# A change to a kernel

A Trainium2 kernel in raw Bass. Each change is traced through the code before it is run; then its result is given, and at the end why.

## The inputs

From the reference program:

~~~python
kernel_name = 'mk_gnn_preln_d2_gnn_r8_844b83'
~~~

The reference program's inputs, by name, type and shape:

~~~text
x: float32 [6250, 512]
src: int32 [100000]
dst: int32 [100000]
edge_attr_8: float32 [100000, 8]
L0_gnn_W: float32 [512, 512]
L0_gnn_b: float32 [512]
L0_gnn_w_att_src: float32 [8, 64]
L0_gnn_w_att_dst: float32 [8, 64]
L1_gnn_W_self: float32 [512, 512]
L1_gnn_W_neigh: float32 [512, 512]
L1_gnn_bias: float32 [512]
L1_gnn_gamma: float32 [512]
L1_gnn_beta: float32 [512]
~~~

## The kernel

This version passes the check below. Parts that the changes do not touch are left out, as marked.

~~~python
import concourse.bass as bass
from concourse import mybir
from contextlib import ExitStack
F32 = mybir.dt.float32
F32R = mybir.dt.float32r
BF16 = mybir.dt.bfloat16
I32 = mybir.dt.int32
ALU = mybir.AluOpType
ACT = mybir.ActivationFunctionType
AX = mybir.AxisListType
N_NODES, N_EDGES, DIM, HEADS = 6250, 100000, 512, 8
HEAD_DIM = DIM // HEADS
P = 128
KC = DIM // P
NT = -(-N_NODES // P)
LAST_ROWS = N_NODES - (NT - 1) * P
CHUNKS = P // HEADS
TILES = -(-N_EDGES // (P * CHUNKS)) * CHUNKS
TPC = TILES // CHUNKS
CHUNK = TPC * P
PAIRS = TILES // 2
LAST_PAIR = (N_EDGES - 1) // (2 * P)
ROWS = TILES // 8
ROW_EDGES = 8 * P
FULL_ROWS = N_EDGES // ROW_EDGES
REST = N_EDGES - FULL_ROWS * ROW_EDGES
FULL_TILES = N_EDGES // P
BUCKETS = NT + 1
PAD_DST = 8000
BIG = 1e38
EPS = 1e-5
SLOPE = 0.2
RING = 8
WEIGHED, WORK = 5, 3
AHEAD = 2
GW = 2 * DIM
EW = HEADS + 1
COUNT_STEPS, PLACE_STEPS = 8, 17
CODE = 512
def wait(eng, sem, value):
    if not (isinstance(value, int) and value <= 0):
        eng.wait_ge(sem, value)
def ring(buf, u, depth, width):
    return buf[:, bass.ds((u % depth) * width, width)]
def gnn_kernel(nc, x, src, dst, dist, w0t, b0, att_src, att_dst, wst, wnt, bias, gamma, beta, out):
    h_tab = nc.dram_tensor("h_tab", (NT * P, DIM), F32).ap()
    es_tab = nc.dram_tensor("es_tab", (NT * P, HEADS), F32).ap()
    x1_tab = nc.dram_tensor("x1_tab", (NT * P, DIM), F32).ap()
    h1_tab = nc.dram_tensor("h1_tab", (NT * P, DIM), F32).ap()
    dst_tab = nc.dram_tensor("dst_tab", (TILES * P, 1), I32).ap()
    src_tab = nc.dram_tensor("src_tab", (TILES * P, 1), I32).ap()
    dist_tab = nc.dram_tensor("dist_tab", (TILES * P, HEADS), F32).ap()
    ctx = ExitStack()
    with ctx:
        def sb(name, shape, dt=F32):
            return ctx.enter_context(nc.sbuf_tensor(name, shape, dt))
        def sem(name):
            return ctx.enter_context(nc.semaphore(name))
# ... lines 59 to 61 left out
        iota_f = sb("iota_f", [P, P])
        first_i = sb("first_i", [P, NT + 1], I32)
        first_f = sb("first_f", [P, NT + 1])
# ... lines 65 to 73 left out
        dst_e = sb("dst_e", [P, TILES])
# ... lines 75 to 80 left out
        hn = [sb(f"hn{k}", [P, DIM]) for k in range(2)]
# ... lines 82 to 92 left out
        rdeg = sb("rdeg", [P, NT])
# ... lines 94 to 97 left out
        bnd_f = sb("bnd_f", [1, 64])
        code_f = sb("code_f", [1, 64])
        code = sb("code", [1, 64], I32)
        iod = [sb(f"iod{k}", [P, P]) for k in range(2)]
        oh_b = sb("oh_b", [P, 2 * P], BF16)
        ohT_b = sb("ohT_b", [P, 2 * P], BF16)
        red = sb("red", [P, 2 * HEADS])
        oh_first = [sb(f"oh_first{t}", [P, P]) for t in range(2)]
        oh_rest = [sb(f"oh_rest{t}", [P, P]) for t in range(2)]
        ohr_first = [sb(f"ohr_first{t}", [P, P], F32R) for t in range(2)]
        ohr_rest = [sb(f"ohr_rest{t}", [P, P], F32R) for t in range(2)]
# ... lines 109 to 118 left out
        r9 = [sb(f"r9{k}", [P, EW]) for k in range(2)]
        rr = [sb(f"rr{k}", [P, EW]) for k in range(2)]
        with nc.sbuf_tensor("edf", [P, 2 * CHUNK], F32) as edf:
            pass
        with nc.sbuf_tensor("msg", [P, WEIGHED * GW], F32) as msg:
# ... lines 124 to 129 left out
        ps = [ctx.enter_context(nc.psum_tensor(f"bank{b}", [P, 512], F32)) for b in range(8)]
# ... lines 131 to 163 left out
        st_in = [sem(f"st_in{k}") for k in range(2)]
        eg_in = [sem(f"eg_in{k}") for k in range(2)]
        es_mv = [sem(f"es_mv{k}") for k in range(2)]
        d_iod = sem("d_iod"); d_oh = sem("d_oh"); d_tr = sem("d_tr"); d_cp = sem("d_cp"); d_mm = sem("d_mm")
        d_red = sem("d_red"); d_add = sem("d_add"); d_zero = sem("d_zero")
        t_tr = sem("t_tr"); t_cp = sem("t_cp"); t_x = sem("t_x"); t_v = sem("t_v"); t_pe = sem("t_pe")
        t_bt = sem("t_bt"); t_z = sem("t_z"); t_e = sem("t_e"); t_ex = sem("t_ex"); t_co = sem("t_co")
        g_in = [sem(f"g_in{k}") for k in range(RING)]
        in0 = sem("in0"); idx0 = sem("idx0"); msg0 = sem("msg0"); iod0 = sem("iod0")
        hot_f0 = sem("hot_f0"); hot_a0 = sem("hot_a0"); hot_b0 = sem("hot_b0")
        done_f0 = sem("done_f0"); done_a0 = sem("done_a0"); done_b0 = sem("done_b0")
        xl = [sem(f"xl{k}") for k in range(2)]
        x1_out = [sem(f"x1_out{k}") for k in range(2)]
        h1_out = [sem(f"h1_out{k}") for k in range(2)]
        f_r9 = sem("f_r9"); f_rr = sem("f_rr"); f_w = sem("f_w"); f_x1 = sem("f_x1"); f_st = sem("f_st")
        f_mv = sem("f_mv"); f_sd = sem("f_sd"); f_rs = sem("f_rs"); f_nm = sem("f_nm"); f_h1 = sem("f_h1")
        in1 = sem("in1"); idx1 = sem("idx1"); hi1 = sem("hi1"); lo1 = sem("lo1"); iod1 = sem("iod1")
        hot_f1 = sem("hot_f1"); hot_a1 = sem("hot_a1"); hot_b1 = sem("hot_b1")
        done_f1 = sem("done_f1"); done_a1 = sem("done_a1"); done_b1 = sem("done_b1")
        hl = [sem(f"hl{k}") for k in range(2)]
# ... lines 184 to 196 left out
        def part_of_coef(first, n):
            return coef[:, first:first + n]
# ... lines 199 to 211 left out
        def disorder(eng):
            eng.wait_ge(o_flag, 1)
            c = eng.value_load(flag[0:1, 0:1], min_val=0, max_val=N_EDGES)
            return eng.snap(c)
        def sort_tiles(eng, body):
            body(0, P)
            with eng.Fori(1, FULL_TILES) as t:
                body(t, P)
            body(FULL_TILES, N_EDGES - FULL_TILES * P)
        def bounds(eng, d):
            c = eng.value_load(code[0:1, bass.ds(d, 1)], min_val=0, max_val=LAST_PAIR * CODE + LAST_PAIR)
            lo = nc.s_assert_within(c // CODE, 0, LAST_PAIR, skip_runtime_bounds_check_because="a count of pairs")
            hi = nc.s_assert_within(c % CODE, 0, LAST_PAIR, skip_runtime_bounds_check_because="a count of pairs")
            return eng.snap(lo), eng.snap(hi)
        def rest_of(eng, lo, hi, body):
            with eng.If(lo < hi):
                with eng.Fori(lo + 1, hi + 1) as u:
                    body(u)
                eng.nop()
            eng.nop()
        def second_then_rest(eng, lo, hi, second, between, body, after=None, last=None):
            second_pair = nc.s_assert_within(lo + 1, 1, LAST_PAIR, skip_runtime_bounds_check_because="lo < hi")
            with eng.If(lo < hi):
                second(second_pair)
                eng.nop()
            between()
            with eng.If(lo < hi):
                if after:
                    after(second_pair)
                with eng.If(lo + 1 < hi):
                    with eng.Fori(lo + 2, hi + 1) as u:
                        body(u)
                    eng.nop()
                if last:
                    last(hi)
                eng.nop()
            eng.nop()
        def node_tiles(eng, body, peeled=2):
            for d in range(peeled):
                body(d, d % 2)
            with eng.Fori(peeled // 2, NT // 2 - 1) as j:
                body(2 * j, 0)
                body(2 * j + 1, 1)
            for d in range(NT - 3, NT):
                body(d, d % 2)
        def tiles_by_two(eng, body):
            body(0, 0, 0)
            body(1, 1, 0)
            with eng.Fori(1, NT // 2) as j:
                body(2 * j, 0, j)
                body(2 * j + 1, 1, j)
            body(NT - 1, 0, NT // 2)
        def from_tile(d, first):
            return not isinstance(d, int) or d >= first
        def in_tiles(d):
            return not isinstance(d, int) or 0 <= d < NT
        def tile_done(eng, d, lo, done_f, done_b):
            eng.wait_ge(done_f, d)
            eng.wait_ge(done_b, lo + WORK)
        def slot_free(eng, firsts, u, done_f, done_b):
            wait(eng, done_f, firsts)
            wait(eng, done_b, u)
        @block.sync
        def _(sp):
            def edge_rows(part, of, width, signal, skip=0):
                n, rest = FULL_ROWS * ROW_EDGES * width, REST * width - skip
                sp.dma_start(part[0:FULL_ROWS, :],
                             of[skip:n + skip].rearrange("(r e) -> r e", r=FULL_ROWS)).then_inc(signal, 16)
                sp.dma_start(part[FULL_ROWS:FULL_ROWS + 1, 0:rest],
                             of[n + skip:n + skip + rest].rearrange("(r e) -> r e", r=1)).then_inc(signal, 16)
            sp.wait_ge(padded, 5)
            edge_rows(dst_c, dst, 1, o_in)
# ... lines 284 to 288 left out
            def edge_loads(dst, src, dist):
                edge_rows(src_c, src, 1, s_ec)
                edge_rows(dist_c, dist.rearrange("e h -> (e h)"), HEADS, s_dist)
                for row, of in ((row_b0, b0), (row_as, att_src), (row_ad, att_dst)):
                    load_row(row, of, s_row)
                for c in range(CHUNKS):
                    n = min(CHUNK, N_EDGES - c * CHUNK)
                    sp.dma_start(dst_s[c * HEADS:(c + 1) * HEADS, 0:n],
                                 dst[c * CHUNK:c * CHUNK + n].rearrange("(a n) -> a n", a=1)
                                 .to_broadcast([HEADS, n])).then_inc(s_ds, 16)
            def load_row(row, of, signal):
                sp.dma_start(row[:, :], of.rearrange("(a n) -> a n", a=1).to_broadcast([P, DIM])).then_inc(signal, 16)
            def column(of, t, n):
                return of[bass.ds(t * P, n)].rearrange("(p a) -> p a", a=1)
            def feed_count(t, n):
                sp.wait_ge(c_v[0], COUNT_STEPS * t + 1)
                sp.dma_start(dst_col[0:n, :], column(dst, t, n)).then_inc(c_in[0], 16)
            def feed_place(t, n):
                for q in range(3):
                    wait(sp, c_o[q], 16 * t)
                sp.wait_ge(c_v[1], PLACE_STEPS * t + 1)
                sp.dma_start(dst_col[0:n, :], column(dst, t, n)).then_inc(c_in[1], 16)
                sp.dma_start(src_col[0:n, :], column(src, t, n)).then_inc(c_src, 16)
                sp.dma_start(dist_col[0:n, :], dist[bass.ds(t * P, n), :]).then_inc(c_dist, 16)
# ... lines 313 to 327 left out
            def store(i, k):
                sp.wait_ge(a_h, i + 1)
                sp.dma_start(h_tab[bass.ds(i * P, P), :], ho[k][:, :]).then_inc(h_out[k], 16)
                sp.wait_ge(a_es, i + 1)
                sp.dma_start(es_tab[bass.ds(i * P, P), :], es_st[k][:, :]).then_inc(es_out[k], 16)
            def load(i, k, n=P):
                sp.wait_ge(a_h0, i - 1)
                sp.dma_start(xt[k][0:n, :], x[bass.ds(i * P, n), :]).then_inc(x_in[k], 16)
# ... lines 336 to 345 left out
            def hand(j, k):
                sp.dma_start(st_i[k][:, :], src_g[:, bass.ds(j * CHUNKS, CHUNKS)]).then_inc(st_in[k], 16)
            def move(j, k, n):
                sp.wait_ge(eg_in[k], 16 * CHUNKS * (n + 1))
                sp.dma_start(es_all[:, bass.ds(j * P, P)], es_r[k][:, :]).then_inc(es_mv[k], 16)
# ... lines 351 to 392 left out
            def place(t, n):
                pool.wait_ge(c_v[1], PLACE_STEPS * (t + 1))
                pool.wait_ge(c_src, 16 * (t + 1))
                pool.wait_ge(c_dist, 16 * (t + 1))
                pool.sem_inc(p_go, 1)
                for q, (tab, col) in enumerate(((dst_tab, dst_col), (src_tab, src_col), (dist_tab, dist_col))):
                    pool.indirect_dma_start(tab, bass.IndirectOffsetOnAxis(ap=place_i, axis=0), col,
                                            None).then_inc(c_o[q], 16)
# ... lines 401 to 404 left out
            def products(i, k, n):
                pool.wait_ge(a_h, i + 1)
                wait(pool, a_es, i - 1)
                pool.tensor_tensor(ms[k][:, :], ho[k][:, :], row_as[:, :], ALU.mult).then_inc(a_ms, 1)
                wait(pool, a_ed, i - 1)
                pool.tensor_tensor(md[k][:, :], ho[k][:, :], row_ad[:, :], ALU.mult).then_inc(a_md, 1)
# ... lines 411 to 413 left out
            def group(k, n):
                pool.wait_ge(st_in[k], 16 * (n + 1))
                wait(pool, es_mv[k], 16 * n)
                pool.sem_inc(p_go, 1)
                for c in range(CHUNKS):
                    pool.indirect_dma_start(
                        es_r[k][:, c * HEADS:(c + 1) * HEADS], None, es_tab,
                        bass.IndirectOffsetOnAxis(ap=st_i[k][:, c:c + 1], axis=0)).then_inc(eg_in[k], 16)
# ... lines 422 to 428 left out
                def pair(i, m):
                    u, k = RING * i + m, m % RING
                    pool.wait_ge(idx_ready, u + 1)
                    wait(pool, used, u + 1 - RING)
                    pool.sem_inc(p_go, 1)
                    for t in range(2):
                        pool.indirect_dma_start(
                            g_ring[:, k * GW + t * DIM:k * GW + (t + 1) * DIM], None, table,
                            bass.IndirectOffsetOnAxis(ap=idx_ring[:, 2 * m + t:2 * m + t + 1], axis=0)
                        ).then_inc(landed[k], 16)
# ... lines 439 to 450 left out
        def _(act):
            def normalise(i, k, n):
                act.wait_ge(a_mv, i + 1)
                act.activation(sd[k][:, :], mv[k][:, 1:2], ACT.Sqrt, bias=eps_c[:, :]).then_inc(a_sd, 1)
                act.wait_ge(a_nm, i + 1)
                wait(act, a_tr, i - 1)
                act.activation(hn[k][:, :], xt[k][:, :], ACT.Relu, bias=nm[k][:, :],
                               scale=rs[k][:, :]).then_inc(a_h0, 1)
                act.wait_ge(a_tr, i + 1)
                wait(act, a_mm, i - 1)
                act.copy(hT[k][:, :], ps[k][:, :]).then_inc(a_hT, 1)
            act.wait_ge(k_cf, 1)
            tiles_by_two(act, normalise)
            def step_d(d, u):
                s = d + u
                act.wait_ge(d_tr, s + 2)
                act.wait_ge(d_mm, s + 1)
                act.copy(ohT_b[:, :], ps[2][:, 0:P].bitcast(BF16)).then_inc(d_cp, 1)
            def tile_d(d, k):
                lo, hi = bounds(act, d)
                step_d(d, lo)
                rest_of(act, lo, hi, lambda u: step_d(d, u))
# ... lines 473 to 480 left out
            act.activation(ex3[:, :, 0:HEADS], ex3[:, :, 0:HEADS], ACT.Exp).then_inc(t_ex, 1)
            def stage(u, ready):
                act.copy(idx_ring[:, bass.ds((u % RING) * 2, 2)], src_e[:, bass.ds(2 * u, 2)]).then_inc(ready, 1)
            for u in range(RING):
                stage(u, idx0)
            for k in range(2):
                act.dma_start(xt[k][:, :], x[k * P:(k + 1) * P, :]).then_inc(xl[k], 16)
            def new_pair0(u):
                act.wait_ge(in0, u + 1)
                stage(u + RING, idx0)
            def normalise0(d, k):
                act.wait_ge(f_rr, d + 1)
                wait(act, x1_out[k], 8 * (d - k))
                for h in range(HEADS):
                    cols = slice(h * HEAD_DIM, (h + 1) * HEAD_DIM)
                    last = act.activation(hn[k][:, cols], ps[k][:, cols], ACT.Copy, scale=rr[k][:, h:h + 1])
                last.then_inc(f_w, 1)
            def flush0(d, k):
                act.wait_ge(f_mv, d + 1)
                act.activation(sd[k][:, :], mv[k][:, 1:2], ACT.Sqrt, bias=eps_c[:, :]).then_inc(f_sd, 1)
                act.wait_ge(f_nm, d + 1)
                wait(act, h1_out[k], 8 * (d - k))
                act.activation(ho[k][:, :], hn[k][:, :], ACT.Relu, bias=nm[k][:, :],
                               scale=rs[k][:, :]).then_inc(f_h1, 1)
                act.dma_start(x1_tab[bass.ds(d * P, P), :], hn[k][:, :]).then_inc(x1_out[k], 16)
                act.wait_ge(f_h1, d + 1)
                act.dma_start(h1_tab[bass.ds(d * P, P), :], ho[k][:, :]).then_inc(h1_out[k], 16)
            def tile0(d, k):
                lo, hi = bounds(act, d)
                if from_tile(d, 2):
                    flush0(d - 2, k)
                    n = LAST_ROWS if isinstance(d, int) and d == NT - 1 else P
                    act.dma_start(xt[k][0:n, :], x[bass.ds(d * P, n), :]).then_inc(xl[k], 16)
                if from_tile(d, 1):
                    normalise0(d - 1, 1 - k)
                rest_of(act, lo, hi, lambda u: new_pair0(u + 1))
            new_pair0(0)
            new_pair0(1)
            node_tiles(act, tile0, 4)
            flush0(NT - 2, 1)
            normalise0(NT - 1, 0)
            flush0(NT - 1, 0)
            act.wait_ge(in0, PAIRS)
            for u in range(RING):
                stage(u, idx1)
            for k in range(2):
                act.wait_ge(x1_out[k], 16 * ((NT + 1 - k) // 2))
            for k in range(2):
                act.wait_ge(h1_out[k], 16 * ((NT + 1 - k) // 2))
            def load_tile(d, k):
                act.dma_start(ho[k][:, :], h1_tab[bass.ds(d * P, P), :]).then_inc(hl[k], 16)
            def load_x1(d, k):
                act.dma_start(xt[k][:, :], x1_tab[bass.ds(d * P, P), :]).then_inc(x1l[k], 16)
            def split(u):
                act.wait_ge(in1, u + 1)
                act.activation(ring(hi_r, u, WORK, GW), ring(g_ring, u, RING, GW), ACT.Copy).then_inc(hi1, 1)
                stage(u + RING, idx1)
            def new_pair1(d, u):
                slot_free(act, d + 1, u, done_f1, done_b1)
                split(u)
            def transposed1(d, k):
                act.wait_ge(m_htr, d + 1)
                wait(act, m_self, d - 1)
                act.copy(hT[k][:, :], ps[4][:, :]).then_inc(m_hT, 1)
                act.wait_ge(m_mtr, d + 1)
                wait(act, m_y, d - 1)
                act.copy(mT[k][:, :], ps[5][:, :]).then_inc(m_mT, 1)
            def mean1(d, k, lo):
                tile_done(act, d + 1, lo, done_f1, done_b1)
                wait(act, m_mtr, d - 1)
                act.activation(hn[k][:, :], ps[k][:, :], ACT.Copy, scale=rdeg[:, bass.ds(d, 1)]).then_inc(m_mn, 1)
            def sqrt1(d, k):
                act.wait_ge(n_mv, d + 1)
                act.activation(sd[k][:, :], mv[k][:, 1:2], ACT.Sqrt, bias=eps_c[:, :]).then_inc(n_sd, 1)
            def normalise1(d, k):
                act.wait_ge(n_nm, d + 1)
                wait(act, y_out[k], 8 * (d - k))
                act.activation(yo[k][:, :], ps[6 + k][:, :], ACT.Identity, bias=nm[k][:, :],
                               scale=rs[k][:, :]).then_inc(n_yn, 1)
            def store1(d, k, n=P):
                act.wait_ge(n_o, d + 1)
                act.dma_start(out[bass.ds(d * P, n), :], yo[k][0:n, :]).then_inc(y_out[k], 16)
            def load_h1(d, k):
                act.dma_start(ho[k][:, :], h1_tab[bass.ds(d * P, P), :]).then_inc(hl[k], 16)
            def load_x1(d, k):
                act.dma_start(xt[k][:, :], x1_tab[bass.ds(d * P, P), :]).then_inc(x1l[k], 16)
            def between1(d, k, lo):
                if in_tiles(d - 4):
                    normalise1(d - 4, k)
                if in_tiles(d - 2):
                    transposed1(d - 2, k)
                    if in_tiles(d):
                        load_h1(d, k)
                if in_tiles(d - 5):
                    store1(d - 5, 1 - k)
                if in_tiles(d - 3):
                    load_x1(d - 3, 1 - k)
                    sqrt1(d - 3, 1 - k)
                if in_tiles(d - 1):
                    mean1(d - 1, 1 - k, lo)
            def tile1(d, k):
                lo, hi = bounds(act, d)
                between1(d, k, lo)
                rest_of(act, lo, hi, lambda u: new_pair1(d, u + 1))
# ... lines 585 to 596 left out
        def _(pe):
# ... lines 598 to 601 left out
            def count(t, n):
                pe.wait_ge(c_v[0], COUNT_STEPS * t + 7)
                mm(ps[0][:, 0:BUCKETS], lo_hot, hi_hot, start=True, stop=True).then_inc(c_pe[0], 1)
            def look_up(t, n):
                pe.wait_ge(c_v[1], PLACE_STEPS * t + 8)
                mm(ps[0][:, 0:BUCKETS], lo_hot, hi_hot, start=True, stop=True)
                mm(ps[3][:, 0:P], ones_m, diag, start=True, stop=True)
                pe.transpose(ps[1][:, 0:P], lo_hot, ident[:, :]).then_inc(c_pe[1], 1)
                pe.wait_ge(c_v[1], PLACE_STEPS * t + 9)
                mm(ps[2][:, 0:BUCKETS], lo_hotT, table, start=True, stop=True).then_inc(c_pe[1], 1)
# ... lines 612 to 629 left out
            def project(i, k, n):
                pe.wait_ge(a_h0, i + 1)
                wait(pe, a_hT, i - 1)
                for c in range(KC):
                    last = pe.transpose(ps[k][:, c * P:(c + 1) * P], hn[k][:, c * P:(c + 1) * P], ident[:, :])
                last.then_inc(a_tr, 1)
                pe.wait_ge(a_hT, i + 1)
                wait(pe, a_hb, i - 1)
                for c in range(KC):
                    last = mm(ps[2 + k][:, :], hT[k][:, c * P:(c + 1) * P], w0[:, c * DIM:(c + 1) * DIM],
                              start=(c == 0), stop=(c == KC - 1))
                last.then_inc(a_mm, 1)
# ... lines 642 to 658 left out
            def step_d(d, u):
                s = d + u
                pe.wait_ge(d_oh, s + 1)
                pe.wait_ge(d_cp, s + 1)
                for i in range(2):
                    last = pe.transpose(ps[2][:, i * P // 2:(i + 1) * P // 2].bitcast(BF16),
                                        oh_b[:, i * P:(i + 1) * P], ident_b[:, :])
                last.then_inc(d_tr, 1)
                pe.wait_ge(d_cp, s + 2)
                pe.wait_ge(d_red, s + 1)
                for i in range(2):
                    last = mm(ps[3][:, i * 3 * HEADS:(i + 1) * 3 * HEADS], ohT_b[:, i * P:(i + 1) * P],
                              ed3[:, bass.ds(d * 3 * HEADS, 3 * HEADS)], start=True, stop=True)
                last.then_inc(d_mm, 1)
            def tile_d(d, k):
                lo, hi = bounds(pe, d)
                step_d(d, lo)
                rest_of(pe, lo, hi, lambda u: step_d(d, u))
# ... lines 677 to 701 left out
                last.then_inc(t_bt, 1)
            pe.sem_inc(done_a0, 1)
            pe.sem_inc(done_b0, WORK)
            pe.wait_ge(t_co, 2)
            def add0(k, one_hot, u, t, start):
                mm(ps[k][:, :], one_hot[:, :], msg[:, bass.ds((u % WEIGHED) * GW + t * DIM, DIM)],
                   start=start, stop=True, skip_group_check=True)
                return mm(ps[2 + k][:, 0:EW], one_hot[:, :], ex_buf[:, bass.ds((2 * u + t) * EW, EW)],
                          start=start, stop=True, skip_group_check=True)
            def first0(d, u, k):
                pe.wait_ge(msg0, u + 1)
                pe.wait_ge(hot_f0, d + 1)
                add0(k, oh_first[0], u, 0, True)
                add0(k, oh_first[1], u, 1, False).then_inc(done_f0, 1)
            def step0(u, k):
                pe.wait_ge(msg0, u + 1)
                pe.wait_ge(hot_a0, u)
                add0(k, oh_rest[0], u, 0, False).then_inc(done_a0, 1)
                pe.wait_ge(hot_b0, u)
                add0(k, oh_rest[1], u, 1, False).then_inc(done_b0, 1)
            def tile0(d, k):
                lo, hi = bounds(pe, d)
                wait(pe, f_w, d - 1)
                first0(d, lo, k)
                rest_of(pe, lo, hi, lambda u: step0(u, k))
# ... lines 727 to 730 left out
            pe.wait_ge(s_w1, 80)
            def add1(k, one_hot, u, t, start):
                for part in (hi_r, lo_r):
                    last = mm(ps[k][:, :], one_hot[:, :], part[:, bass.ds((u % WORK) * GW + t * DIM, DIM)],
                              start=start and part is hi_r, stop=True, skip_group_check=True)
                return last
            def first1(d, u, k):
                pe.wait_ge(lo1, u + 1)
                pe.wait_ge(hot_f1, d + 1)
                add1(k, ohr_first[0], u, 0, True)
                add1(k, ohr_first[1], u, 1, False).then_inc(done_f1, 1)
            def step1(u, k):
                pe.wait_ge(lo1, u + 1)
                pe.wait_ge(hot_a1, u)
                add1(k, ohr_rest[0], u, 0, False).then_inc(done_a1, 1)
                pe.wait_ge(hot_b1, u)
                add1(k, ohr_rest[1], u, 1, False).then_inc(done_b1, 1)
            def transpose1(d, k):
                pe.wait_ge(hl[k], 8 * (d - k) + 16)
                wait(pe, m_hT, d)
                for c in range(KC):
                    last = pe.transpose(ps[4][:, c * P:(c + 1) * P], ho[k][:, c * P:(c + 1) * P], ident[:, :])
                last.then_inc(m_htr, 1)
                pe.wait_ge(m_mn, d + 1)
                wait(pe, m_mT, d)
                for c in range(KC):
                    last = pe.transpose(ps[5][:, c * P:(c + 1) * P], hn[k][:, c * P:(c + 1) * P], ident[:, :])
                last.then_inc(m_mtr, 1)
            def own1(d, k):
                pe.wait_ge(m_hT, d + 1)
                wait(pe, n_yn, d - 1)
                mm(ps[6 + k][:, :], ones_r, row_bias[0:1, :], start=True, stop=False)
                for c in range(KC):
                    last = mm(ps[6 + k][:, :], hT[k][:, c * P:(c + 1) * P], ws[:, c * DIM:(c + 1) * DIM],
                              start=False, stop=False)
                last.then_inc(m_self, 1)
            def neighbours1(d, k):
                pe.wait_ge(m_mT, d + 1)
                for c in range(KC):
                    last = mm(ps[6 + k][:, :], mT[k][:, c * P:(c + 1) * P], wn[:, c * DIM:(c + 1) * DIM],
                              start=False, stop=(c == KC - 1))
                last.then_inc(m_y, 1)
            def tile1(d, k):
                lo, hi = bounds(pe, d)
                wait(pe, m_mn, d - 1)
                first1(d, lo, k)
                if in_tiles(d - 2):
                    own1(d - 2, k)
                def between():
                    if in_tiles(d - 2):
                        neighbours1(d - 2, k)
                    if in_tiles(d - 1):
                        transpose1(d - 1, 1 - k)
                second_then_rest(pe, lo, hi, lambda u: step1(u, k), between, lambda u: step1(u, k))
# ... lines 785 to 791 left out
        def _(dve):
# ... lines 793 to 813 left out
                def step(ins):
                    done[0] += 1
                    ins.then_inc(c_v[q], 1)
                    dve.wait_ge(c_v[q], per_tile * t + done[0])
# ... lines 818 to 831 left out
            def count(t, n):
                step = one_hots(0, t, n, COUNT_STEPS)
                dve.wait_ge(c_pe[0], t + 1)
                step(tt(table, table, ps[0][:, 0:BUCKETS], ALU.add))
# ... lines 836 to 883 left out
            def stats(src_t, k, s_st, s_mv, d):
                dve.bn_stats(st[k][:, :], src_t).then_inc(s_st, 1)
                dve.wait_ge(s_st, d + 1)
                dve.sem_inc(v_go, 1)
                dve.bn_aggr(mv[k][:, :], st[k][:, :]).then_inc(s_mv, 1)
            def scale_and_shift(k, s_mv, s_sd, s_rs, s_nm, d):
                dve.wait_ge(s_sd, d + 1)
                dve.reciprocal(rs[k][:, :], sd[k][:, :]).then_inc(s_rs, 1)
                dve.wait_ge(s_rs, d + 1)
                stt(nm[k][:, :], mv[k][:, 0:1], -1.0, rs[k][:, :], ALU.mult, ALU.mult).then_inc(s_nm, 1)
            def norm_stats(i, k, n):
                dve.wait_ge(x_in[k], 16 * (n + 1))
                stats(xt[k][:, :], k, a_st, a_mv, i)
                wait(dve, a_h0, i - 1)
                scale_and_shift(k, a_mv, a_sd, a_rs, a_nm, i)
            def head_terms(i, k, n):
                dve.wait_ge(a_mm, i + 1)
                wait(dve, h_out[k], 16 * n)
                wait(dve, a_md, i - 1)
                tt(ho[k][:, :], ps[2 + k][:, :], row_b0[:, :], ALU.add).then_inc(a_hb, 1)
                dve.wait_ge(a_hb, i + 1)
                stt(ho[k][:, :], ho[k][:, :], SLOPE, ho[k][:, :], ALU.mult, ALU.max).then_inc(a_h, 1)
            def head_sums(i, k, n):
                dve.wait_ge(a_ms, i + 1)
                wait(dve, es_out[k], 16 * n)
                dve.tensor_reduce(es_st[k][:, :], ms[k][:, :].rearrange("p (h e) -> p h e", h=HEADS), AX.X,
                                  ALU.add).then_inc(a_es, 1)
                dve.wait_ge(a_md, i + 1)
                dve.tensor_reduce(ed_n[:, bass.ds(i * HEADS, HEADS)],
                                  md[k][:, :].rearrange("p (h e) -> p h e", h=HEADS), AX.X, ALU.add).then_inc(a_ed, 1)
# ... lines 914 to 940 left out
            dve.wait_ge(b_row, 1)
            stt(code_f[:, 0:63], bnd_f[:, 0:63], float(CODE), bnd_f[:, 1:64], ALU.mult, ALU.add).then_inc(b_row, 1)
            dve.wait_ge(b_row, 2)
            copy(code[:, 0:63], code_f[:, 0:63]).then_inc(b_code, 1)
# ... lines 945 to 957 left out
            dve.wait_ge(s_ds, 16 * CHUNKS)
            tt(same[:, 1:CHUNK], dst_s[:, 1:CHUNK], dst_s[:, 0:CHUNK - 1], ALU.is_equal).then_inc(e_same, 1)
            copy(ends[:, 2:3], dst_s[:, 0:1])
            copy(ends[:, 3:4], dst_s[:, CHUNK - 1:CHUNK]).then_inc(e_same, 1)
            dve.wait_ge(e_same, 1)
            ts(same[:, 1:CHUNK], same[:, 1:CHUNK], 2 * BIG, -BIG, ALU.mult, ALU.add).then_inc(e_same, 1)
            dve.memset(same[:, 0:1], BIG)
            dve.memset(same[:, CHUNK:CHUNK + 1], BIG)
            dve.wait_ge(e_tr, 20)
            dve.memset(ed_e, 0.0).then_inc(d_zero, 1)
            dve.memset(ex3[:, :, HEADS:EW], 1.0)
            dve.memset(coef[:, TILES * HEADS:], 0.0)
            def new_iod(d, k, signal):
                ts(iod[k][:, :], iota_f[:, :], first_f[:, bass.ds(d, 1)], None, ALU.add).then_inc(signal, 1)
            def hot_d(d, u, k):
                dve.wait_ge(d_tr, d + u + 1)
                ts(oh_b[:, 0:P], iod[k][:, :], dst_e[:, bass.ds(2 * u, 1)], None, ALU.is_equal)
                ts(oh_b[:, P:2 * P], iod[k][:, :], dst_e[:, bass.ds(2 * u + 1, 1)], None, ALU.is_equal).then_inc(d_oh, 1)
            def add_d(s, u):
                dve.wait_ge(d_mm, s + 2)
                wait(dve, d_add, s)
                dve.tensor_reduce(red[:, :].rearrange("p (i h) -> p i h", i=2),
                                  ps[3][:, 0:6 * HEADS].rearrange("p (i q h) -> p i h q", i=2, q=3), AX.X,
                                  ALU.add).then_inc(d_red, 1)
                dve.wait_ge(d_red, s + 2)
                o = ed_e[:, bass.ds(2 * u * HEADS, 2 * HEADS)]
                tt(o, o, red[:, :], ALU.add).then_inc(d_add, 1)
            def tile_d(d, k):
                lo, hi = bounds(dve, d)
                new_iod(d, k, d_iod)
                dve.wait_ge(d_iod, d + 1)
                hot_d(d, lo, k)
                if not isinstance(d, int) or d >= 1:
                    add_d(d + lo - 1, lo)
                def body(u):
                    hot_d(d, u, k)
                    add_d(d + u - 1, u - 1)
                rest_of(dve, lo, hi, body)
            dve.sem_inc(d_red, 1)
# ... lines 997 to 1000 left out
            for k in range(2):
                dve.wait_ge(es_mv[k], 16 * ((TPC + 1 - k) // 2))
            dve.wait_ge(d_add, NT + LAST_PAIR)
            by_group = "p (c j h) -> p j c h"
            tt(ex3[:, :, 0:HEADS].rearrange("p (c j) h -> p j c h", j=TPC),
               es_all.rearrange("p (j c h) -> p j c h", c=CHUNKS, h=HEADS),
               ed_e.rearrange(by_group, c=CHUNKS, h=HEADS), ALU.add).then_inc(t_x, 1)
            dve.wait_ge(t_cp, -(-TPC // 4))
            dve.wait_ge(e_same, 3)
            v = [0]
            def link(ins):
                v[0] += 1
                ins.then_inc(t_v, 1)
                dve.wait_ge(t_v, v[0])
            def forward(initial):
                return dve.tensor_tensor_scan(fwd, same[:, 0:CHUNK], scan[:, :], initial, ALU.min, ALU.max)
            def backward(o, initial):
                return dve.tensor_tensor_scan(o[:, ::-1], same[:, CHUNK:0:-1], fwd[:, ::-1], initial, ALU.min, ALU.max)
# ... lines 1019 to 1054 left out
            for g in range(0, TPC, 4):
# ... lines 1056 to 1058 left out
                tt(mx_e.rearrange(by_group, c=CHUNKS, h=HEADS)[:, sel],
                   ps[g // 4 % 2][:, 0:m * P].rearrange("p (j c h) -> p j c h", c=CHUNKS, h=HEADS),
                   ed_e.rearrange(by_group, c=CHUNKS, h=HEADS)[:, sel], ALU.add).then_inc(t_z, 1)
            dve.wait_ge(t_z, n_g4)
            link(stt(mx_e, mx_e, SLOPE, mx_e, ALU.mult, ALU.max))
# ... lines 1064 to 1067 left out
            c8 = coef[:, 0:TILES * HEADS].rearrange("p (t h) -> p t h", h=HEADS)
            dve.wait_ge(e_ev, 20)
            tt(c8, c8, e8, ALU.mult).then_inc(t_co, 1)
            dve.memset(iod[0][0:1, 0:1], 0.0).then_inc(t_co, 1)
            dve.wait_ge(t_co, 2)
            def weigh(u):
                dve.wait_ge(in0, u + 1)
                tt(ring(msg, u, WEIGHED, GW).rearrange("p (a e) -> p a e", e=HEAD_DIM),
                   ring(g_ring, u, RING, GW).rearrange("p (a e) -> p a e", e=HEAD_DIM),
                   coef[:, bass.ds(2 * u * HEADS, 2 * HEADS)].unsqueeze(2).to_broadcast([P, 2 * HEADS, HEAD_DIM]),
                   ALU.mult).then_inc(msg0, 1)
            def one_hot(buf, k, u, t):
                return ts(buf[:, :], iod[k][:, :], dst_e[:, bass.ds(2 * u + t, 1)], None, ALU.is_equal)
            def hot_first(d, u, k, bufs, ready, done, numbers):
                wait(dve, done, d)
                dve.wait_ge(numbers, d + 1)
                one_hot(bufs[0], k, u, 0)
                one_hot(bufs[1], k, u, 1).then_inc(ready, 1)
            def hot_rest(u, k, bufs, ready_a, ready_b, done_a, done_b):
                dve.wait_ge(done_a, u)
                one_hot(bufs[0], k, u, 0).then_inc(ready_a, 1)
                dve.wait_ge(done_b, u - 1 + WORK)
                one_hot(bufs[1], k, u, 1).then_inc(ready_b, 1)
            def divisors0(d, k, lo):
                tile_done(dve, d + 1, lo, done_f0, done_b0)
                ts(r9[k][:, 0:HEADS], ps[2 + k][:, 0:HEADS], 0.5, None, ALU.max)
                ts(r9[k][:, HEADS:EW], ps[2 + k][:, HEADS:EW], 1.0, None, ALU.max).then_inc(f_r9, 1)
                dve.wait_ge(f_r9, d + 1)
                wait(dve, f_w, d - 1)
                dve.reciprocal(rr[k][:, :], r9[k][:, :]).then_inc(f_rr, 1)
                dve.wait_ge(f_rr, d + 1)
                copy(rdeg[:, bass.ds(d, 1)], rr[k][:, HEADS:EW])
            def moments0(d, k):
                dve.wait_ge(f_w, d + 1)
                dve.wait_ge(xl[k], 8 * (d - k) + 16)
                tt(hn[k][:, :], hn[k][:, :], xt[k][:, :], ALU.add).then_inc(f_x1, 1)
                dve.wait_ge(f_x1, d + 1)
                stats(hn[k][:, :], k, f_st, f_mv, d)
            def shift0(d, k):
                wait(dve, f_h1, d - 1)
                scale_and_shift(k, f_mv, f_sd, f_rs, f_nm, d)
            def tile0(d, k):
                lo, hi = bounds(dve, d)
                def hots(u):
                    hot_rest(u, k, oh_rest, hot_a0, hot_b0, done_a0, done_b0)
                def between():
                    if from_tile(d, 1):
                        divisors0(d - 1, 1 - k, lo)
                    if from_tile(d, 2):
                        moments0(d - 2, k)
                        shift0(d - 2, k)
                    if in_tiles(d + 1):
                        new_iod(d + 1, 1 - k, iod0)
                        hot_first(d + 1, hi, 1 - k, oh_first, hot_f0, done_f0, iod0)
                def body(u):
                    hots(u)
                    weigh(u + AHEAD - 1)
                second_then_rest(dve, lo, hi, hots, between, body, last=lambda u: weigh(u + AHEAD))
            for u in range(AHEAD + 1):
                weigh(u)
            new_iod(0, 0, iod0)
            hot_first(0, 0, 0, oh_first, hot_f0, done_f0, iod0)
            node_tiles(dve, tile0, 4)
            moments0(NT - 2, 1)
            divisors0(NT - 1, 0, LAST_PAIR)
            shift0(NT - 2, 1)
            moments0(NT - 1, 0)
            shift0(NT - 1, 0)
            def new_pair1(u):
                dve.wait_ge(hi1, u + 1)
                tt(ring(lo_r, u, WORK, GW), ring(g_ring, u, RING, GW), ring(hi_r, u, WORK, GW).bitcast(F32),
                   ALU.subtract).then_inc(lo1, 1)
            def moments1(d, k):
                dve.wait_ge(m_y, d + 1)
                stats(ps[6 + k][:, :], k, n_st, n_mv, d)
            def final1(d, k):
                dve.wait_ge(n_yn, d + 1)
                tt(yo[k][:, :], yo[k][:, :], row_gamma[:, :], ALU.mult).then_inc(n_g, 1)
                dve.wait_ge(n_g, d + 1)
                tt(yo[k][:, :], yo[k][:, :], row_beta[:, :], ALU.add).then_inc(n_b, 1)
                dve.wait_ge(n_b, d + 1)
                dve.wait_ge(x1l[k], 8 * (d - k) + 16)
                tt(yo[k][:, :], yo[k][:, :], xt[k][:, :], ALU.add).then_inc(n_o, 1)
            def between1(d, k):
                if in_tiles(d - 3):
                    moments1(d - 3, 1 - k)
                if in_tiles(d - 4):
                    final1(d - 4, k)
                if in_tiles(d - 3):
                    scale_and_shift(1 - k, n_mv, n_sd, n_rs, n_nm, d - 3)
            def tile1(d, k):
                lo, hi = bounds(dve, d)
                def hots(u):
                    hot_rest(u, k, ohr_rest, hot_a1, hot_b1, done_a1, done_b1)
                def body(u):
                    hots(u)
                    new_pair1(u + 1)
                def between():
                    between1(d, k)
                    if in_tiles(d + 1):
                        if from_tile(d, 1):
                            tile_done(dve, d, lo, done_f1, done_b1)
                        new_iod(d + 1, 1 - k, iod1)
                        hot_first(d + 1, hi, 1 - k, ohr_first, hot_f1, done_f1, iod1)
                second_then_rest(dve, lo, hi, hots, between, body, after=lambda u: new_pair1(u + 1))
            dve.memset(ones_r, 1.0).then_inc(m_one, 1)
            for u in range(2):
                new_pair1(u)
            new_iod(0, 0, iod1)
            hot_first(0, 0, 0, ohr_first, hot_f1, done_f1, iod1)
            node_tiles(dve, tile1, 6)
            for d in range(NT, NT + 4):
                between1(d, d % 2)
def kernel(x, src, dst, edge_attr_8, L0_gnn_W, L0_gnn_b, L0_gnn_w_att_src, L0_gnn_w_att_dst,
# ... lines 1182 to 1194 left out
    args = [nc.dram_tensor(k, a.shape, mybir.dt.from_np(a.dtype), kind="ExternalInput").ap()
            for k, a in arrays.items()]
    out = nc.dram_tensor("out", (N_NODES, DIM), F32, kind="ExternalOutput").ap()
# ... lines 1198 to 1200 left out
~~~

## The check

Each version is built for the chip and then run in the instruction-level simulator with its race detector on. The run must end, and the outputs must be finite and agree with the reference within bounds. A version can fail by a data race, a semaphore race, a deadlock, NaN or inf, wrong values, a read of memory that it has not written, or a refusal by the build. The simulator fills memory that was never written with NaN and refuses most reads of bytes that still belong to an earlier tile.

## Change 1, to the kernel above

~~~diff
--- before.py
+++ after.py
@@ -98,7 +98,6 @@
         bnd_f = sb("bnd_f", [1, 64])
         code_f = sb("code_f", [1, 64])
         code = sb("code", [1, 64], I32)
-        iod = [sb(f"iod{k}", [P, P]) for k in range(2)]
         oh_b = sb("oh_b", [P, 2 * P], BF16)
         ohT_b = sb("ohT_b", [P, 2 * P], BF16)
         red = sb("red", [P, 2 * HEADS])
@@ -164,12 +163,12 @@
         st_in = [sem(f"st_in{k}") for k in range(2)]
         eg_in = [sem(f"eg_in{k}") for k in range(2)]
         es_mv = [sem(f"es_mv{k}") for k in range(2)]
-        d_iod = sem("d_iod"); d_oh = sem("d_oh"); d_tr = sem("d_tr"); d_cp = sem("d_cp"); d_mm = sem("d_mm")
+        d_oh = sem("d_oh"); d_tr = sem("d_tr"); d_cp = sem("d_cp"); d_mm = sem("d_mm")
         d_red = sem("d_red"); d_add = sem("d_add"); d_zero = sem("d_zero")
         t_tr = sem("t_tr"); t_cp = sem("t_cp"); t_x = sem("t_x"); t_v = sem("t_v"); t_pe = sem("t_pe")
         t_bt = sem("t_bt"); t_z = sem("t_z"); t_e = sem("t_e"); t_ex = sem("t_ex"); t_co = sem("t_co")
         g_in = [sem(f"g_in{k}") for k in range(RING)]
-        in0 = sem("in0"); idx0 = sem("idx0"); msg0 = sem("msg0"); iod0 = sem("iod0")
+        in0 = sem("in0"); idx0 = sem("idx0"); msg0 = sem("msg0")
         hot_f0 = sem("hot_f0"); hot_a0 = sem("hot_a0"); hot_b0 = sem("hot_b0")
         done_f0 = sem("done_f0"); done_a0 = sem("done_a0"); done_b0 = sem("done_b0")
         xl = [sem(f"xl{k}") for k in range(2)]
@@ -177,7 +176,7 @@
         h1_out = [sem(f"h1_out{k}") for k in range(2)]
         f_r9 = sem("f_r9"); f_rr = sem("f_rr"); f_w = sem("f_w"); f_x1 = sem("f_x1"); f_st = sem("f_st")
         f_mv = sem("f_mv"); f_sd = sem("f_sd"); f_rs = sem("f_rs"); f_nm = sem("f_nm"); f_h1 = sem("f_h1")
-        in1 = sem("in1"); idx1 = sem("idx1"); hi1 = sem("hi1"); lo1 = sem("lo1"); iod1 = sem("iod1")
+        in1 = sem("in1"); idx1 = sem("idx1"); hi1 = sem("hi1"); lo1 = sem("lo1")
         hot_f1 = sem("hot_f1"); hot_a1 = sem("hot_a1"); hot_b1 = sem("hot_b1")
         done_f1 = sem("done_f1"); done_a1 = sem("done_a1"); done_b1 = sem("done_b1")
         hl = [sem(f"hl{k}") for k in range(2)]
@@ -229,23 +228,26 @@
                     body(u)
                 eng.nop()
             eng.nop()
-        def second_then_rest(eng, lo, hi, second, between, body, after=None, last=None):
+        def second_then_rest(eng, lo, hi, second, between, body, after=None, end=None, last=None):
             second_pair = nc.s_assert_within(lo + 1, 1, LAST_PAIR, skip_runtime_bounds_check_because="lo < hi")
-            with eng.If(lo < hi):
-                second(second_pair)
+            def if_second(step):
+                with eng.If(lo < hi):
+                    step()
+                    eng.nop()
                 eng.nop()
+            if_second(lambda: second(second_pair))
             between()
-            with eng.If(lo < hi):
-                if after:
-                    after(second_pair)
-                with eng.If(lo + 1 < hi):
-                    with eng.Fori(lo + 2, hi + 1) as u:
-                        body(u)
-                    eng.nop()
-                if last:
-                    last(hi)
+            if after:
+                if_second(lambda: after(second_pair))
+            with eng.If(lo + 1 < hi):
+                with eng.Fori(lo + 2, hi + 1) as u:
+                    body(u)
                 eng.nop()
             eng.nop()
+            if end:
+                end()
+            if last:
+                if_second(lambda: last(hi))
         def node_tiles(eng, body, peeled=2):
             for d in range(peeled):
                 body(d, d % 2)
@@ -491,35 +493,42 @@
             def normalise0(d, k):
                 act.wait_ge(f_rr, d + 1)
                 wait(act, x1_out[k], 8 * (d - k))
+                act.copy(rdeg[:, bass.ds(d, 1)], rr[k][:, HEADS:EW])
                 for h in range(HEADS):
                     cols = slice(h * HEAD_DIM, (h + 1) * HEAD_DIM)
                     last = act.activation(hn[k][:, cols], ps[k][:, cols], ACT.Copy, scale=rr[k][:, h:h + 1])
                 last.then_inc(f_w, 1)
-            def flush0(d, k):
+            def sqrt0(d, k):
                 act.wait_ge(f_mv, d + 1)
                 act.activation(sd[k][:, :], mv[k][:, 1:2], ACT.Sqrt, bias=eps_c[:, :]).then_inc(f_sd, 1)
+                act.dma_start(x1_tab[bass.ds(d * P, P), :], hn[k][:, :]).then_inc(x1_out[k], 16)
+            def normed0(d, k):
                 act.wait_ge(f_nm, d + 1)
                 wait(act, h1_out[k], 8 * (d - k))
                 act.activation(ho[k][:, :], hn[k][:, :], ACT.Relu, bias=nm[k][:, :],
                                scale=rs[k][:, :]).then_inc(f_h1, 1)
-                act.dma_start(x1_tab[bass.ds(d * P, P), :], hn[k][:, :]).then_inc(x1_out[k], 16)
                 act.wait_ge(f_h1, d + 1)
                 act.dma_start(h1_tab[bass.ds(d * P, P), :], ho[k][:, :]).then_inc(h1_out[k], 16)
             def tile0(d, k):
                 lo, hi = bounds(act, d)
+                if from_tile(d, 3):
+                    normed0(d - 3, 1 - k)
+                if from_tile(d, 1):
+                    normalise0(d - 1, 1 - k)
                 if from_tile(d, 2):
-                    flush0(d - 2, k)
+                    sqrt0(d - 2, k)
                     n = LAST_ROWS if isinstance(d, int) and d == NT - 1 else P
                     act.dma_start(xt[k][0:n, :], x[bass.ds(d * P, n), :]).then_inc(xl[k], 16)
-                if from_tile(d, 1):
-                    normalise0(d - 1, 1 - k)
                 rest_of(act, lo, hi, lambda u: new_pair0(u + 1))
             new_pair0(0)
             new_pair0(1)
-            node_tiles(act, tile0, 4)
-            flush0(NT - 2, 1)
+            node_tiles(act, tile0, 6)
+            normed0(NT - 3, 0)
             normalise0(NT - 1, 0)
-            flush0(NT - 1, 0)
+            sqrt0(NT - 2, 1)
+            normed0(NT - 2, 1)
+            sqrt0(NT - 1, 0)
+            normed0(NT - 1, 0)
             act.wait_ge(in0, PAIRS)
             for u in range(RING):
                 stage(u, idx1)
@@ -702,7 +711,7 @@
                 last.then_inc(t_bt, 1)
             pe.sem_inc(done_a0, 1)
             pe.sem_inc(done_b0, WORK)
-            pe.wait_ge(t_co, 2)
+            pe.wait_ge(t_co, 1)
             def add0(k, one_hot, u, t, start):
                 mm(ps[k][:, :], one_hot[:, :], msg[:, bass.ds((u % WEIGHED) * GW + t * DIM, DIM)],
                    start=start, stop=True, skip_group_check=True)
@@ -967,12 +976,13 @@
             dve.memset(ed_e, 0.0).then_inc(d_zero, 1)
             dve.memset(ex3[:, :, HEADS:EW], 1.0)
             dve.memset(coef[:, TILES * HEADS:], 0.0)
-            def new_iod(d, k, signal):
-                ts(iod[k][:, :], iota_f[:, :], first_f[:, bass.ds(d, 1)], None, ALU.add).then_inc(signal, 1)
-            def hot_d(d, u, k):
+            def one_hot(o, d, u, t):
+                return ts(o, iota_f[:, :], first_f[:, bass.ds(d, 1)], dst_e[:, bass.ds(2 * u + t, 1)],
+                          ALU.add, ALU.is_equal)
+            def hot_d(d, u):
                 dve.wait_ge(d_tr, d + u + 1)
-                ts(oh_b[:, 0:P], iod[k][:, :], dst_e[:, bass.ds(2 * u, 1)], None, ALU.is_equal)
-                ts(oh_b[:, P:2 * P], iod[k][:, :], dst_e[:, bass.ds(2 * u + 1, 1)], None, ALU.is_equal).then_inc(d_oh, 1)
+                one_hot(oh_b[:, 0:P], d, u, 0)
+                one_hot(oh_b[:, P:2 * P], d, u, 1).then_inc(d_oh, 1)
             def add_d(s, u):
                 dve.wait_ge(d_mm, s + 2)
                 wait(dve, d_add, s)
@@ -984,13 +994,11 @@
                 tt(o, o, red[:, :], ALU.add).then_inc(d_add, 1)
             def tile_d(d, k):
                 lo, hi = bounds(dve, d)
-                new_iod(d, k, d_iod)
-                dve.wait_ge(d_iod, d + 1)
-                hot_d(d, lo, k)
+                hot_d(d, lo)
                 if not isinstance(d, int) or d >= 1:
                     add_d(d + lo - 1, lo)
                 def body(u):
-                    hot_d(d, u, k)
+                    hot_d(d, u)
                     add_d(d + u - 1, u - 1)
                 rest_of(dve, lo, hi, body)
             dve.sem_inc(d_red, 1)
@@ -1068,35 +1076,28 @@
             c8 = coef[:, 0:TILES * HEADS].rearrange("p (t h) -> p t h", h=HEADS)
             dve.wait_ge(e_ev, 20)
             tt(c8, c8, e8, ALU.mult).then_inc(t_co, 1)
-            dve.memset(iod[0][0:1, 0:1], 0.0).then_inc(t_co, 1)
-            dve.wait_ge(t_co, 2)
+            dve.wait_ge(t_co, 1)
             def weigh(u):
                 dve.wait_ge(in0, u + 1)
                 tt(ring(msg, u, WEIGHED, GW).rearrange("p (a e) -> p a e", e=HEAD_DIM),
                    ring(g_ring, u, RING, GW).rearrange("p (a e) -> p a e", e=HEAD_DIM),
                    coef[:, bass.ds(2 * u * HEADS, 2 * HEADS)].unsqueeze(2).to_broadcast([P, 2 * HEADS, HEAD_DIM]),
                    ALU.mult).then_inc(msg0, 1)
-            def one_hot(buf, k, u, t):
-                return ts(buf[:, :], iod[k][:, :], dst_e[:, bass.ds(2 * u + t, 1)], None, ALU.is_equal)
-            def hot_first(d, u, k, bufs, ready, done, numbers):
+            def hot_first(d, u, bufs, ready, done):
                 wait(dve, done, d)
-                dve.wait_ge(numbers, d + 1)
-                one_hot(bufs[0], k, u, 0)
-                one_hot(bufs[1], k, u, 1).then_inc(ready, 1)
-            def hot_rest(u, k, bufs, ready_a, ready_b, done_a, done_b):
+                one_hot(bufs[0][:, :], d, u, 0)
+                one_hot(bufs[1][:, :], d, u, 1).then_inc(ready, 1)
+            def hot_rest(d, u, bufs, ready_a, ready_b, done_a, done_b):
                 dve.wait_ge(done_a, u)
-                one_hot(bufs[0], k, u, 0).then_inc(ready_a, 1)
+                one_hot(bufs[0][:, :], d, u, 0).then_inc(ready_a, 1)
                 dve.wait_ge(done_b, u - 1 + WORK)
-                one_hot(bufs[1], k, u, 1).then_inc(ready_b, 1)
+                one_hot(bufs[1][:, :], d, u, 1).then_inc(ready_b, 1)
             def divisors0(d, k, lo):
                 tile_done(dve, d + 1, lo, done_f0, done_b0)
-                ts(r9[k][:, 0:HEADS], ps[2 + k][:, 0:HEADS], 0.5, None, ALU.max)
-                ts(r9[k][:, HEADS:EW], ps[2 + k][:, HEADS:EW], 1.0, None, ALU.max).then_inc(f_r9, 1)
+                ts(r9[k][:, :], ps[2 + k][:, 0:EW], 0.5, None, ALU.max).then_inc(f_r9, 1)
                 dve.wait_ge(f_r9, d + 1)
                 wait(dve, f_w, d - 1)
                 dve.reciprocal(rr[k][:, :], r9[k][:, :]).then_inc(f_rr, 1)
-                dve.wait_ge(f_rr, d + 1)
-                copy(rdeg[:, bass.ds(d, 1)], rr[k][:, HEADS:EW])
             def moments0(d, k):
                 dve.wait_ge(f_w, d + 1)
                 dve.wait_ge(xl[k], 8 * (d - k) + 16)
@@ -1109,27 +1110,27 @@
             def tile0(d, k):
                 lo, hi = bounds(dve, d)
                 def hots(u):
-                    hot_rest(u, k, oh_rest, hot_a0, hot_b0, done_a0, done_b0)
+                    hot_rest(d, u, oh_rest, hot_a0, hot_b0, done_a0, done_b0)
                 def between():
                     if from_tile(d, 1):
                         divisors0(d - 1, 1 - k, lo)
                     if from_tile(d, 2):
                         moments0(d - 2, k)
+                def end():
+                    if in_tiles(d + 1):
+                        hot_first(d + 1, hi, oh_first, hot_f0, done_f0)
+                    if from_tile(d, 2):
                         shift0(d - 2, k)
-                    if in_tiles(d + 1):
-                        new_iod(d + 1, 1 - k, iod0)
-                        hot_first(d + 1, hi, 1 - k, oh_first, hot_f0, done_f0, iod0)
                 def body(u):
                     hots(u)
                     weigh(u + AHEAD - 1)
-                second_then_rest(dve, lo, hi, hots, between, body, last=lambda u: weigh(u + AHEAD))
+                second_then_rest(dve, lo, hi, hots, between, body, end=end, last=lambda u: weigh(u + AHEAD))
             for u in range(AHEAD + 1):
                 weigh(u)
-            new_iod(0, 0, iod0)
-            hot_first(0, 0, 0, oh_first, hot_f0, done_f0, iod0)
+            hot_first(0, 0, oh_first, hot_f0, done_f0)
             node_tiles(dve, tile0, 4)
+            divisors0(NT - 1, 0, LAST_PAIR)
             moments0(NT - 2, 1)
-            divisors0(NT - 1, 0, LAST_PAIR)
             shift0(NT - 2, 1)
             moments0(NT - 1, 0)
             shift0(NT - 1, 0)
@@ -1158,23 +1159,19 @@
             def tile1(d, k):
                 lo, hi = bounds(dve, d)
                 def hots(u):
-                    hot_rest(u, k, ohr_rest, hot_a1, hot_b1, done_a1, done_b1)
+                    hot_rest(d, u, ohr_rest, hot_a1, hot_b1, done_a1, done_b1)
                 def body(u):
                     hots(u)
                     new_pair1(u + 1)
                 def between():
                     between1(d, k)
                     if in_tiles(d + 1):
-                        if from_tile(d, 1):
-                            tile_done(dve, d, lo, done_f1, done_b1)
-                        new_iod(d + 1, 1 - k, iod1)
-                        hot_first(d + 1, hi, 1 - k, ohr_first, hot_f1, done_f1, iod1)
+                        hot_first(d + 1, hi, ohr_first, hot_f1, done_f1)
                 second_then_rest(dve, lo, hi, hots, between, body, after=lambda u: new_pair1(u + 1))
             dve.memset(ones_r, 1.0).then_inc(m_one, 1)
             for u in range(2):
                 new_pair1(u)
-            new_iod(0, 0, iod1)
-            hot_first(0, 0, 0, ohr_first, hot_f1, done_f1, iod1)
+            hot_first(0, 0, ohr_first, hot_f1, done_f1)
             node_tiles(dve, tile1, 6)
             for d in range(NT, NT + 4):
                 between1(d, d % 2)
~~~

### Trace

1. The hunks in order.
   - `iod` is removed, with the semaphores `d_iod`, `iod0` and `iod1`.
   - `second_then_rest` is flattened and gains `end`.
   - ACT: `normalise0` writes `rdeg`. `flush0` splits into `sqrt0` and `normed0`. The `tile0` order, peel count 6 and tail change.
   - PE waits for `t_co` at 1 instead of 2.
   - DVE: a two-operation `one_hot` reads `iota_f`, `first_f` and `dst_e`, and feeds `oh_b`, `oh_first`, `oh_rest`, `ohr_*`. The `t_co` memset goes.
   - `divisors0` becomes one max at 0.5 and drops its `f_rr` wait and copy. In phase 0 `hot_first` and `shift0` move to `end`, and the tail is reordered. Phase 1 drops `tile_done`.

2. Is the fused one-hot legal and equal? `ts(o, iota_f, first_f[...], dst_e[...], ALU.add, ALU.is_equal)` has the argument order of `ts(same, same, 2 * BIG, -BIG, mult, add)`. Both pointer scalars are F32, so they share a dtype, as the Trainium skill's DVE page on scalar operands requires of two pointers in one instruction. The two operations give the old value without the fp32 buffer between. Outputs BF16, F32 and F32R are the old ones. Column `d+1` reaches 48 and `first_f` has 50 columns. Closed.

3. Does removing `d_iod` expose a read? The old `new_iod` already read `iota_f` and `first_f` at the same place. `dst_e` was read after `wait_ge(d_iod, d + 1)`. Its writer lies in left-out lines, so whether that wait also covered `dst_e` cannot be settled here. `hot_d` still waits `d_tr`, after `e_tr` at 20. A small doubt remains.

4. Control flow. For lo = hi both conditions are false, so only `between` and `end` run, as for the old body. For hi = lo+1: second(lo+1), `between`, `after(lo+1)`, no loop, `end`, `last(hi)`. For hi = lo+3: the loop covers lo+2 and lo+3. Weighing enters at lo+2 done; the body gives lo+3 and lo+4, last gives hi+2 = lo+5. With hi = lo+1, last gives lo+3. No pair is skipped. The ring has 5 slots: weigh(hi+2) overwrites pair hi-3. `hot_rest(hi)` waited `done_b0 >= hi+2`, which is 3 + (hi-1), so step hi-1 is finished, and hi-3 too. Closed.

5. Can phase 0 stall? Take tile 10.
   - DVE `divisors0(9)` needs `done_f0 >= 10` and `done_b0 >= lo+3`, from PE's tile 9. PE tile 9 needs `f_w >= 8`, from ACT's `normalise0(7)` in tile 8.
   - DVE `moments0(8)` needs `f_w >= 9`, from `normalise0(8)` in ACT tile 9.
   - ACT tile 10 starts with `normed0(7)`, needing `f_nm >= 8`, from `shift0(7)` at DVE tile 9's end. Then `normalise0(9)` needs `f_rr >= 10`, and `sqrt0(8)` needs `f_mv >= 9`; both come from DVE's `between`.
   - DVE `end`: `hot_first(11)` needs `done_f0 >= 11`, PE's `first0(10)`, which needs `hot_f0 >= 11` from tile 9's end, `f_w >= 9`, and `msg0 >= lo+1`, already weighed. `shift0(8)` needs `f_h1 >= 7` (`normed0(6)`, ACT tile 9) and `f_sd >= 9` (`sqrt0(8)`, ACT tile 10).
   - ACT's `new_pair0(hi+1)` of tile 9 needs `in0 >= hi+2`. The pool's `used` threshold for that pair is hi-6, far behind the weighed pairs, if `used` is `msg0` in this pass (left out).
   No cycle.

6. First and last trips. ACT tile 3: `normed0(0,0)`, whose `h1_out` wait is 0 and is skipped. Tile 5: `normed0(2,0)` waits 16. The loop starts at 6, where `normed0(3,1)` waits `8*(3-1)=16`, one odd store. At the tail NT = 49: tile 48 did `normed0(45)`, `normalise0(47)`, `sqrt0(46)`. Then `normed0(46)`; `normalise0(48)` waits `x1_out[0] >= 384`, 24 even stores 0..46, all issued. It needs `f_rr >= 49`, and DVE does `divisors0(48)` first, waiting `f_w >= 47`. `moments0(47)` needs `f_w >= 48`, done. `sqrt0(47)` then `shift0(47)`, `normed0(47)`, and `moments0(48)` with `xl[0] >= 400` = 25 loads (1 initial plus 24). Complete.

7. Do the delayed reads race? `normed0(d-3)` reads `hn[1-k]` before `normalise0(d-1)` overwrites it, and ACT waits `f_h1` in between. The x1 store now issues in `sqrt0` after `f_mv`, which follows the DVE add through `f_x1`; `x1_out` guards the next writer. `xt[k]` is reloaded after `f_mv >= d-1`, so the add has read it. `nm[k]` and `rs[k]` of tile d-2 are written after `wait(dve, f_h1, d - 3)`, and that count covers `normed0(d-4)`. `sd[k]` is rewritten after ACT saw `f_nm >= d-3`. `mv[k]` of d-2 comes after `shift0(d-4)`, at tile d-2's end, and `sqrt0(d-4)` was awaited there. The DVE shift reading `mv` waits `f_sd`, which follows `f_mv`. All closed.

8. `rdeg` on ACT: the source `rr[k][:, 8:9]` is complete at `f_rr >= d+1`. The copy precedes the activation that raises `f_w`, and ScalarE is strict FIFO by the Trainium skill's PSUM page; DVE rewrites `rr` only after `f_w`. The later `mean1` reads `rdeg` on ACT itself: `f_w`, then DVE's `f_mv`, then ACT's wait in `sqrt0` orders the write before it, for tile 48 as well. All 49 columns are written (48 in `tile0`, one in the tail). Closed.

9. Value of the divisor: `max(count, 0.5)` equals the old `max(count, 1.0)` for counts of 1 or more. For count 0 the factor is 2 instead of 1, applied to a neighbour sum of zero, hence still 0. Finite and equal.

10. The removed `f_rr` wait on DVE: `r9[k]` for d follows the reciprocal of d-2. `moments0(d-2)`, awaited before or in that chain, took `f_w >= d-1`, and ACT raised that after `f_rr >= d-1`. Is this really before `divisors0(d)`? That runs in tile d+1, and `moments0(d-2)` ran in tile d. Yes. PSUM `ps[2+k]` is rewritten by `first0(d+2)` after `f_w >= d+1`, which is after its reader, the max in `divisors0`.

11. `t_co`: the product `tt(c8, ...)` raises 1, and both visible waits ask for 1, so `coef` is written before `weigh`. The removed memset wrote only `iod`. A left-out waiter at 2 would hang; none is printed.

12. Phase 1's dropped `tile_done`: `hot_first(d+1)` waits `done_f1 >= d+1`, i.e. PE's `first1(d)`, issued after all of tile d-1; this guards `ohr_first`. The dropped wait guarded the readers of `iod`, and those were DVE instructions. `lo_r` is guarded through `hi1` by ACT's `slot_free`; `ohr_rest` by `done_a1` and `done_b1`. Phase 1 starts on DVE after `shift0(48)`, and `hi_r` writes follow ACT's `f_mv >= 49`, so all phase 0 matmuls are finished. Closed.

13. Weighing: every printed line closes. The riskiest new access is `normed0`'s late read of `hn`, `nm` and `rs`, closed by `wait(dve, f_h1, d - 1)` in `shift0` and by `normed0(d - 3, 1 - k)` standing before `normalise0(d - 1, 1 - k)`. What remains is the left-out writer of `dst_e` and any left-out use of `t_co`. The forecast is a pass.

Verdict before the run: it passes the check (chance of passing: 86 in 100).

### Result

The version passed the check.

## Why change 1 passed

A near version deadlocked:

~~~text
DeadlockException: Deadlock detected!
simulate(): machine quiescent with 6 timeline(s) still parked — deadlock:
  Core 0: SP waits for PL, PL waits for ACT, ACT waits for DVE, DVE waits for SP.
  The program has branches, so an instruction said to be still to come may never run.
  Core 0: SP is stuck at I-342 (EventSemaphore): g_in1 (Sem168) is 352 and must be >= 384. PL I-876 (DMACopy, kernel.py:437) adds 16 on each pass of its loop, and PL is stuck in that loop at I-871; 5 more instructions would add to it.
[cut]
~~~

From that version to this one (the hunks that bear on the fault; one other is left out):

~~~diff
--- before.py
+++ after.py
@@ -499,29 +499,35 @@
                     last = act.activation(hn[k][:, cols], ps[k][:, cols], ACT.Copy, scale=rr[k][:, h:h + 1])
                 last.then_inc(f_w, 1)
-            def flush0(d, k):
+            def sqrt0(d, k):
                 act.wait_ge(f_mv, d + 1)
                 act.activation(sd[k][:, :], mv[k][:, 1:2], ACT.Sqrt, bias=eps_c[:, :]).then_inc(f_sd, 1)
+                act.dma_start(x1_tab[bass.ds(d * P, P), :], hn[k][:, :]).then_inc(x1_out[k], 16)
+            def normed0(d, k):
                 act.wait_ge(f_nm, d + 1)
                 wait(act, h1_out[k], 8 * (d - k))
                 act.activation(ho[k][:, :], hn[k][:, :], ACT.Relu, bias=nm[k][:, :],
                                scale=rs[k][:, :]).then_inc(f_h1, 1)
-                act.dma_start(x1_tab[bass.ds(d * P, P), :], hn[k][:, :]).then_inc(x1_out[k], 16)
                 act.wait_ge(f_h1, d + 1)
                 act.dma_start(h1_tab[bass.ds(d * P, P), :], ho[k][:, :]).then_inc(h1_out[k], 16)
             def tile0(d, k):
                 lo, hi = bounds(act, d)
+                if from_tile(d, 3):
+                    normed0(d - 3, 1 - k)
+                if from_tile(d, 1):
+                    normalise0(d - 1, 1 - k)
                 if from_tile(d, 2):
-                    flush0(d - 2, k)
+                    sqrt0(d - 2, k)
                     n = LAST_ROWS if isinstance(d, int) and d == NT - 1 else P
                     act.dma_start(xt[k][0:n, :], x[bass.ds(d * P, n), :]).then_inc(xl[k], 16)
-                if from_tile(d, 1):
-                    normalise0(d - 1, 1 - k)
                 rest_of(act, lo, hi, lambda u: new_pair0(u + 1))
             new_pair0(0)
             new_pair0(1)
-            node_tiles(act, tile0, 4)
-            flush0(NT - 2, 1)
+            node_tiles(act, tile0, 6)
+            normed0(NT - 3, 0)
             normalise0(NT - 1, 0)
-            flush0(NT - 1, 0)
+            sqrt0(NT - 2, 1)
+            normed0(NT - 2, 1)
+            sqrt0(NT - 1, 0)
+            normed0(NT - 1, 0)
             act.wait_ge(in0, PAIRS)
             for u in range(RING):
~~~

The likeliest break was a wait cycle through the index ring. DVE now runs `shift0(d - 2, k)` in `end`, after tile d's loop of `weigh(u + AHEAD - 1)`, which reaches pair hi+1.

ACT stages indices with `stage(u + RING, idx0)`. After tile d-1 it has staged up to lo+9.

The near version's `flush0(d - 2, k)` waited for `f_nm` from that same tile's `shift0`, ahead of ACT's own `rest_of(... new_pair0(u + 1))`. Once hi - lo is 9 or more, DVE must weigh lo+10. That needs an index ACT has not staged, while ACT waits for DVE.

The message names this ring: SP, PL, ACT, DVE, SP. `g_in1` at 352 is 11 uses of slot 1 at 32 each. The missing use is pair 89, and pairs per tile average about 8, so a tile with lo 79 and hi 88 or more likely triggered it.

Here `normed0(d - 3, 1 - k)` waits only for the previous DVE tile's `shift0`. That tile's loop weighed at most lo+1, well inside the staged lo+9. `normalise0` and `sqrt0` need only `between`, which precedes the loop. The rule comes from the code's waits; the message confirms the ring.

On a chip. No chip run of this version is shown, and a pass in the simulator leaves that open.

The trace in hindsight. The forecast was right. Step 5 decided it: it placed `shift0(7)` at DVE tile 9's end and `normed0(7)` in ACT tile 10, the one-tile lag that breaks the cycle. Step 5's "No cycle" is true but incompletely argued: it never compares the body's weighing up to hi+1 with the indices staged up to lo+9, and step 13 names buffer reuse as the riskiest place instead of this ring. Step 5 also rested on the left-out meaning of `used`. Step 3's doubt about the writer of `dst_e` and step 11's about a left-out `t_co` waiter are settled for this run by the pass.

To carry over. When a producer's signal moves behind a loop fed through a ring, compare how far that loop must run with how far the waiting engine has already fed the ring. If the wait stands before that engine's own feeding loop, it should ask only for the previous trip's signal.
